# A change to a kernel

A Trainium2 kernel in raw Bass. Each change is traced through the code before it is run; then its result is given, and at the end why.

## The inputs

From the reference program:

~~~python
kernel_name = 'mk_dlrm_tower_d1_rec_r8_52bc2c'
~~~

The reference program's inputs, by name, type and shape:

~~~text
dense_ctx: float32 [2048, 16]
ids: int32 [2048, 32]
tbl_0: float32 [1250, 64]
tbl_1: float32 [1000, 64]
tbl_2: float32 [125000, 64]
tbl_3: float32 [1000, 64]
tbl_4: float32 [125000, 64]
tbl_5: float32 [1250, 64]
tbl_6: float32 [12500, 64]
tbl_7: float32 [125000, 64]
tbl_8: float32 [1000, 64]
tbl_9: float32 [1250, 64]
tbl_10: float32 [1250, 64]
tbl_11: float32 [12500, 64]
tbl_12: float32 [12500, 64]
tbl_13: float32 [1000, 64]
tbl_14: float32 [1250, 64]
tbl_15: float32 [12500, 64]
tbl_16: float32 [12500, 64]
tbl_17: float32 [1000, 64]
tbl_18: float32 [1000, 64]
tbl_19: float32 [12500, 64]
tbl_20: float32 [12500, 64]
tbl_21: float32 [1000, 64]
tbl_22: float32 [12500, 64]
tbl_23: float32 [1000, 64]
tbl_24: float32 [1250, 64]
tbl_25: float32 [1000, 64]
tbl_26: float32 [1250, 64]
tbl_27: float32 [1250, 64]
tbl_28: float32 [1000, 64]
tbl_29: float32 [1250, 64]
tbl_30: float32 [1000, 64]
tbl_31: float32 [1000, 64]
W_top1: float32 [544, 512]
b_top1: float32 [512]
W_top2: float32 [512, 256]
b_top2: float32 [256]
W_top3: float32 [256, 1]
L0_rec_kernels: float32 [496, 64, 64]
~~~

## The kernel

This version passes the check below.

~~~python
from contextlib import ExitStack
import concourse.bass as bass
from concourse import mybir
ALU = mybir.AluOpType
ACT = mybir.ActivationFunctionType
F32 = mybir.dt.float32
F32R = mybir.dt.float32r
I32 = mybir.dt.int32
P = 128
FEATURES = 32
D = 64
BATCH = 2048
DENSE = 16
H1 = 512
H2 = 256
CHUNK = 512
CHUNKS = BATCH // CHUNK
TILES = CHUNK // P
ROWS = FEATURES // 2
UNITS = [(m, a) for m in range(ROWS) for a in range(m + 1)]
NU = len(UNITS)
NB = NU // 2
LEFT = FEATURES - 1
KGROUPS = sum(2 * m + 1 for m in range(ROWS))
KBLOCK = 4
KBLOCKS = KGROUPS // KBLOCK
KCOLS = KBLOCK * P
KSLOTS = 4
GSLOTS = 4
XSLOTS = 4
TSLOTS = 3
PSLOTS = 4
AHEAD = 2
ZGROUPS = 64
ZBANKS = -(-2 * NU // ZGROUPS)
Z_LAST_ROWS = 2 * (2 * NU % ZGROUPS) // 4
PAIR_PAD = 32
def unit_at(m, a):
    return m * (m + 1) // 2 + a
def k_groups(u):
    m, a = UNITS[u]
    return [m * m + 2 * a] if a == m else [m * m + 2 * a, m * m + 2 * a + 1]
K_LAST_UNIT = [next(u for u in range(NU) if KBLOCK * b + KBLOCK - 1 in k_groups(u)) for b in range(KBLOCKS)]
TURN_AT = {unit_at(m, 0): m + AHEAD for m in range(ROWS - AHEAD)}
K_SPLIT_AT = {}
for _b in range(KSLOTS, KBLOCKS):
    K_SPLIT_AT.setdefault(K_LAST_UNIT[_b - KSLOTS] + 1, []).append(_b)
def wait(eng, sem, c, per_chunk, n):
    if isinstance(c, int) and c * per_chunk + n <= 0:
        return
    eng.wait_ge(sem, c * per_chunk + n)
def program(nc, ids, dense, tables, kg, w1, w2, columns, y):
    ctx = ExitStack()
    with ctx:
        def sb(name, shape, dt=F32):
            return ctx.enter_context(nc.sbuf_tensor(name, shape, dt))
        def sem(name):
            return ctx.enter_context(nc.semaphore(name))
        x_hi = sb("x_hi", [P, LEFT, CHUNK], F32R)
        x_lo = sb("x_lo", [P, LEFT, CHUNK], F32R)
        x_pair = sb("x_pair", [P, XSLOTS, CHUNK])
        x_rows = sb("x_rows", [P, GSLOTS, TILES, 2 * D])
        k_ring = sb("k_ring", [P, KSLOTS, KCOLS], F32R)
        product = sb("product", [P, PSLOTS, 2, CHUNK])
        w1_sb = sb("w1_sb", [P, ZBANKS, H1])
        w2_sb = sb("w2_sb", [P, H1 // P, H2])
        columns_sb = sb("columns_sb", [P, H1 // P + 2 * (H2 // P)])
        b1_sb, b2_sb, w3_sb = columns_sb[:, 0:4], columns_sb[:, 4:6], columns_sb[:, 6:8]
        z_sb = sb("z_sb", [P, ZBANKS, CHUNK])
        h1_sb = sb("h1_sb", [P, H1 // P, CHUNK])
        h2_sb = sb("h2_sb", [P, H2 // P, CHUNK])
        ident = sb("ident", [P, P])
        selector = sb("selector", [P, 62])
        ids_sb = sb("ids_sb", [P, FEATURES * TILES], I32)
        dense_sb = sb("dense_sb", [P, TILES, PAIR_PAD])
        k_raw = h1_sb
        y_sb = h1_sb[0:1, 0, :]
        ps_t = ctx.enter_context(nc.psum_tensor("ps_t", [P, 2 * TSLOTS, CHUNK], F32))
        ps_z = ctx.enter_context(nc.psum_tensor("ps_z", [P, CHUNK], F32))
        ps_x = ctx.enter_context(nc.psum_tensor("ps_x", [P, CHUNK], F32))
        k_store = nc.dram_tensor("k_store", (P, KGROUPS * P), F32, kind="Internal").ap()
        weights_in = sem("weights_in")
        ones_set = sem("ones_set")
        consts_set = sem("consts_set")
        selector_set = sem("selector_set")
        ids_in = sem("ids_in")
        dense_in = sem("dense_in")
        gathered = [sem(f"gathered{s}") for s in range(GSLOTS)]
        may_gather = sem("may_gather")
        turned = sem("turned")
        hi_ready = sem("hi_ready")
        lo_ready = sem("lo_ready")
        x_ready = sem("x_ready")
        pair_ready = sem("pair_ready")
        k_raw_in = [sem(f"k_raw_in{s}") for s in range(KSLOTS)]
        k_hi_ready = sem("k_hi_ready")
        k_split = sem("k_split")
        k_stored = [sem(f"k_stored{s}") for s in range(KSLOTS)]
        k_loaded = [sem(f"k_loaded{s}") for s in range(KSLOTS)]
        t_ready = sem("t_ready")
        product_ready = sem("product_ready")
        sums_done = sem("sums_done")
        dense_free = sem("dense_free")
        z_copied = sem("z_copied")
        h1_summed = sem("h1_summed")
        h1_ready = sem("h1_ready")
        h2_summed = sem("h2_summed")
        h2_ready = sem("h2_ready")
        y_summed = sem("y_summed")
        y_ready = sem("y_ready")
        y_stored = sem("y_stored")
        WEIGHTS = 3 * 16
        block = ctx.enter_context(nc.Block())
        @block.sync
        def _(sp):
            for b in range(KBLOCKS + 2):
                if b < KBLOCKS:
                    if b >= KSLOTS:
                        sp.wait_ge(k_split, b - KSLOTS + 1)
                    for half in range(2):
                        sp.dma_start(k_raw[half * D:half * D + D, b % KSLOTS, :],
                                     kg[:, b * KCOLS:(b + 1) * KCOLS]).then_inc(k_raw_in[b % KSLOTS], 16)
                if b == 1:
                    sp.dma_start(w1_sb[:], w1.rearrange("(k p) n -> p k n", p=P)).then_inc(weights_in, 16)
                    sp.dma_start(w2_sb[:], w2.rearrange("(k p) n -> p k n", p=P)).then_inc(weights_in, 16)
                    sp.dma_start(columns_sb[:], columns).then_inc(weights_in, 16)
                if b >= 2:
                    o = b - 2
                    sp.wait_ge(k_split, o + 1)
                    sp.dma_start(k_store[:, o * KCOLS:(o + 1) * KCOLS],
                                 k_ring[:, o % KSLOTS, :].bitcast(F32)).then_inc(k_stored[o % KSLOTS], 16)
            for s in range(KSLOTS):
                sp.wait_ge(k_stored[s], 16 * (KBLOCKS // KSLOTS))
            with sp.Fori(1, CHUNKS) as c:
                for b in range(KBLOCKS):
                    if b < KSLOTS:
                        wait(sp, t_ready, c - 1, NU, K_LAST_UNIT[KBLOCKS + b - KSLOTS] + 1)
                    else:
                        wait(sp, t_ready, c, NU, K_LAST_UNIT[b - KSLOTS] + 1)
                    sp.dma_start(k_ring[:, b % KSLOTS, :].bitcast(F32),
                                 k_store[:, b * KCOLS:(b + 1) * KCOLS]).then_inc(k_loaded[b % KSLOTS], 16)
        @block.gpsimd
        def _(pool):
            nc.gpsimd.memset(ident[:], 1.0).then_inc(ones_set, 1)
            pool.wait_ge(ones_set, 1)
            nc.gpsimd.affine_select(out=ident[:], in_=ident[:], compare_op=ALU.is_equal, fill=0.0, base=0,
                                    pattern=[[-1, P]], channel_multiplier=1).then_inc(consts_set, 1)
            pool.wait_ge(consts_set, 1)
            with pool.Fori(0, CHUNKS) as c:
                pool.dma_start(ids_sb[:], ids[bass.ds(c * P, P), :]).then_inc(ids_in, 16)
                pool.wait_ge(ids_in, c * 16 + 16)
                pool.sem_inc(may_gather, 1)
                for m in range(ROWS):
                    if m >= GSLOTS:
                        pool.wait_ge(turned, c * ROWS + m - GSLOTS + 1)
                        pool.sem_inc(may_gather, 1)
                    for f in (2 * m, 2 * m + 1):
                        for t in range(TILES):
                            n = f * TILES + t
                            at = (f % 2) * D
                            nc.gpsimd.indirect_dma_start(
                                x_rows[:, m % GSLOTS, t, at:at + D], None, tables[f],
                                bass.IndirectOffsetOnAxis(ap=ids_sb[:, n:n + 1], axis=0),
                            ).then_inc(gathered[m % GSLOTS], 16)
                pool.wait_ge(dense_free, c + 1)
                pool.dma_start(dense_sb[:, :, Z_LAST_ROWS:Z_LAST_ROWS + DENSE],
                               dense[bass.ds(c * P, P), :].rearrange("p (t k) -> p t k", k=DENSE),
                               ).then_inc(dense_in, 16)
                pool.wait_ge(turned, c * ROWS + ROWS)
        def chunk_tensor(pe, c, first):
            def turn(m):
                uses = ROWS // GSLOTS
                wait(pe, gathered[m % GSLOTS], c, 32 * TILES * uses, 32 * TILES * (m // GSLOTS + 1))
                wait(pe, pair_ready, c, ROWS, m)
                for t in range(TILES):
                    ins = pe.transpose(ps_x[:, t * P:(t + 1) * P], x_rows[:, m % GSLOTS, t, :], ident[:])
                ins.then_inc(turned, 1)
            def stage1(u):
                m, a = UNITS[u]
                if u >= TSLOTS:
                    wait(pe, product_ready, c, NU, u - TSLOTS + 1)
                elif u == 0 and not first:
                    wait(pe, product_ready, c, NU, 0)
                    wait(pe, h1_ready, c, H1 // P, 0)
                    wait(pe, h2_ready, c, H2 // P, 0)
                if a == m:
                    wait(pe, x_ready, c, LEFT, 2 * m + 1)
                elif a == m - 1:
                    wait(pe, x_ready, c, LEFT, 2 * m)
                for g, k in enumerate(k_groups(u)):
                    b, at = divmod(k, KBLOCK)
                    if at == 0:
                        if first:
                            pe.wait_ge(k_split, b + 1)
                        else:
                            wait(pe, k_loaded[b % KSLOTS], c - 1, 16 * (KBLOCKS // KSLOTS),
                                 16 * (b // KSLOTS + 1))
                    weights = k_ring[:, b % KSLOTS, at * P:(at + 1) * P]
                    bank = ps_t[:, 2 * (u % TSLOTS) + g, :]
                    pe.matmul(bank, weights, x_hi[:, 2 * a + g, :], start=True, stop=False)
                    ins = pe.matmul(bank, weights, x_lo[:, 2 * a + g, :], start=False, stop=True)
                ins.then_inc(t_ready, 1)
            def stage2(n):
                wait(pe, product_ready, c, NU, 2 * n + 2)
                bank, at = divmod(4 * n, ZGROUPS)
                if at == 0:
                    wait(pe, z_copied, c, ZBANKS, bank)
                    if n == 0 and not first:
                        wait(pe, y_ready, c, 1, 0)
                pair = at // 4
                for k in range(4):
                    u, g = 2 * n + k // 2, k % 2
                    m, a = UNITS[u]
                    moving = x_pair[:, m % XSLOTS, :] if a == m and g == 1 else product[:, u % PSLOTS, g, :]
                    ins = pe.matmul(ps_z[32 * k:32 * k + 32, :], selector[:, 30 - 2 * pair:62 - 2 * pair],
                                    moving, start=(pair == 0),
                                    stop=(pair == ZGROUPS // 4 - 1 or (n == NB - 1 and k > 0)))
                ins.then_inc(sums_done, 1)
            def mlp():
                wait(pe, dense_in, c, 16, 16)
                for t in range(TILES):
                    ins = pe.matmul(ps_z[0:32, t * P:(t + 1) * P], dense_sb[:, t, :], ident[:],
                                    start=False, stop=(t == TILES - 1))
                ins.then_inc(dense_free, 1)
                if first:
                    pe.wait_ge(weights_in, WEIGHTS)
                wait(pe, product_ready, c, NU, NU)
                for n in range(H1 // P):
                    for k in range(ZBANKS):
                        if n == 0:
                            wait(pe, z_copied, c, ZBANKS, k + 1)
                        ins = pe.matmul(ps_t[:, n, :], w1_sb[:, k, n * P:(n + 1) * P], z_sb[:, k, :],
                                        start=(k == 0), stop=(k == ZBANKS - 1))
                    ins.then_inc(h1_summed, 1)
                for n in range(H2 // P):
                    for k in range(H1 // P):
                        wait(pe, h1_ready, c, H1 // P, k + 1)
                        ins = pe.matmul(ps_t[:, H1 // P + n, :], w2_sb[:, k, n * P:(n + 1) * P],
                                        h1_sb[:, k, :], start=(k == 0), stop=(k == H1 // P - 1))
                    ins.then_inc(h2_summed, 1)
                for k in range(H2 // P):
                    wait(pe, h2_ready, c, H2 // P, k + 1)
                    ins = pe.matmul(ps_z[0:1, :], w3_sb[:, k:k + 1], h2_sb[:, k, :],
                                    start=(k == 0), stop=(k == H2 // P - 1))
                ins.then_inc(y_summed, 1)
            for m in range(AHEAD):
                turn(m)
            for u in range(NU):
                if u in TURN_AT:
                    turn(TURN_AT[u])
                stage1(u)
                if u % 2 == 1 and u >= 3:
                    stage2((u - 3) // 2)
            stage2(NB - 1)
            mlp()
        @block.tensor
        def _(pe):
            pe.wait_ge(consts_set, 1)
            pe.wait_ge(selector_set, 3)
            chunk_tensor(pe, 0, True)
            with pe.Fori(1, CHUNKS) as c:
                chunk_tensor(pe, c, False)
        def chunk_vector(dve, c, first):
            def split_x(m):
                for f in range(2 * m, min(2 * m + 2, LEFT)):
                    lanes = slice((f % 2) * D, (f % 2) * D + D)
                    wait(dve, hi_ready, c, LEFT, f + 1)
                    dve.tensor_tensor(x_lo[lanes, f, :], x_pair[lanes, m % XSLOTS, :], x_hi[lanes, f, :],
                                      ALU.subtract).then_inc(lo_ready, 1)
            def split_k(b):
                dve.wait_ge(k_hi_ready, b + 1)
                dve.tensor_tensor(k_ring[D:P, b % KSLOTS, :], k_raw[D:P, b % KSLOTS, :],
                                  k_ring[D:P, b % KSLOTS, :], ALU.subtract).then_inc(k_split, 1)
            def multiply(u):
                m, a = UNITS[u]
                wait(dve, t_ready, c, NU, u + 1)
                if a == 0:
                    wait(dve, pair_ready, c, ROWS, m + 1)
                if u >= PSLOTS:
                    wait(dve, sums_done, c, NB, (u - PSLOTS) // 2 + 1)
                elif u == 0 and not first:
                    wait(dve, sums_done, c, NB, 0)
                slot = 2 * (u % TSLOTS)
                right = x_pair[:, m % XSLOTS, :]
                if a == m:
                    ins = dve.tensor_tensor(product[:, u % PSLOTS, 0, :], ps_t[:, slot, :], right, ALU.mult)
                else:
                    ins = dve.tensor_tensor(product[:, u % PSLOTS, :, :], ps_t[:, slot:slot + 2, :],
                                            x_pair[:, m % XSLOTS:m % XSLOTS + 1, :].to_broadcast([P, 2, CHUNK]),
                                            ALU.mult)
                ins.then_inc(product_ready, 1)
            if first:
                for b in range(KSLOTS):
                    split_k(b)
            for m in range(AHEAD):
                split_x(m)
            for u in range(NU):
                multiply(u)
                if first:
                    for b in K_SPLIT_AT.get(u, []):
                        split_k(b)
                if u in TURN_AT:
                    split_x(TURN_AT[u])
        @block.vector
        def _(dve):
            dve.memset(selector[:], 0.0).then_inc(selector_set, 1)
            dve.memset(dense_sb[:], 0.0).then_inc(dense_free, 1)
            dve.wait_ge(selector_set, 1)
            dve.memset(selector[0:D, 30:31], 1.0).then_inc(selector_set, 1)
            dve.memset(selector[D:P, 31:32], 1.0).then_inc(selector_set, 1)
            chunk_vector(dve, 0, True)
            with dve.Fori(1, CHUNKS) as c:
                chunk_vector(dve, c, False)
        def chunk_scalar(act, c, first):
            def copy_x(m):
                wait(act, turned, c, ROWS, m + 1)
                if m >= XSLOTS:
                    last = unit_at(m - XSLOTS, m - XSLOTS)
                    wait(act, product_ready, c, NU, last + 1)
                    wait(act, sums_done, c, NB, last // 2 + 1)
                elif m == 0 and not first:
                    wait(act, product_ready, c, NU, 0)
                    wait(act, sums_done, c, NB, 0)
                pair = x_pair[:, m % XSLOTS, :]
                act.copy(pair, ps_x[:]).then_inc(pair_ready, 1)
                wait(act, pair_ready, c, ROWS, m + 1)
                features = range(2 * m, min(2 * m + 2, LEFT))
                own = [slice((f % 2) * D, (f % 2) * D + D) for f in features]
                other = [slice((1 - f % 2) * D, (1 - f % 2) * D + D) for f in features]
                for f, lanes in zip(features, own):
                    act.copy(x_hi[lanes, f, :], pair[lanes, :]).then_inc(hi_ready, 1)
                for f, lanes, far in zip(features, own, other):
                    act.copy(x_hi[far, f, :], pair[lanes, :])
                for f, lanes, far in zip(features, own, other):
                    wait(act, lo_ready, c, LEFT, f + 1)
                    act.copy(x_lo[far, f, :], x_lo[lanes, f, :]).then_inc(x_ready, 1)
            def round_k(b):
                wait(act, k_raw_in[b % KSLOTS], 0, 0, 32 * (b // KSLOTS + 1))
                if b >= KSLOTS:
                    act.wait_ge(t_ready, K_LAST_UNIT[b - KSLOTS] + 1)
                    act.wait_ge(k_stored[b % KSLOTS], 16 * (b // KSLOTS))
                act.copy(k_ring[:, b % KSLOTS, :], k_raw[:, b % KSLOTS, :]).then_inc(k_hi_ready, 1)
            def copy_z(k):
                if k < ZBANKS - 1:
                    wait(act, sums_done, c, NB, (k + 1) * ZGROUPS // 4)
                else:
                    wait(act, dense_free, c, 1, 2)
                act.copy(z_sb[:, k, :], ps_z[:]).then_inc(z_copied, 1)
            if first:
                for b in range(KSLOTS):
                    round_k(b)
            for m in range(AHEAD):
                copy_x(m)
            for u in range(NU):
                if first:
                    for b in K_SPLIT_AT.get(u, []):
                        round_k(b)
                if u in TURN_AT:
                    copy_x(TURN_AT[u])
                if u % (ZGROUPS // 2) == 2 and u > ZGROUPS // 2:
                    copy_z(u // (ZGROUPS // 2) - 1)
            copy_z(ZBANKS - 1)
            if first:
                act.wait_ge(weights_in, WEIGHTS)
            else:
                wait(act, y_stored, c, 16, 0)
            for n in range(H1 // P):
                wait(act, h1_summed, c, H1 // P, n + 1)
                act.activation(h1_sb[:, n, :], ps_t[:, n, :], ACT.Relu, bias=b1_sb[:, n:n + 1]).then_inc(h1_ready, 1)
            for n in range(H2 // P):
                wait(act, h2_summed, c, H2 // P, n + 1)
                act.activation(h2_sb[:, n, :], ps_t[:, H1 // P + n, :], ACT.Relu,
                               bias=b2_sb[:, n:n + 1]).then_inc(h2_ready, 1)
            wait(act, y_summed, c, 1, 1)
            act.copy(y_sb, ps_z[0:1, :]).then_inc(y_ready, 1)
            wait(act, y_ready, c, 1, 1)
            act.dma_start(y[:, bass.ds(c * CHUNK, CHUNK)], y_sb).then_inc(y_stored, 16)
        @block.scalar
        def _(act):
            chunk_scalar(act, 0, True)
            with act.Fori(1, CHUNKS) as c:
                chunk_scalar(act, c, False)
            act.wait_ge(y_stored, 16 * CHUNKS)
def pair_index(i, j):
    return i * (FEATURES - 1) - i * (i - 1) // 2 + j - i - 1
def kernel(**inputs):
    import numpy as np
    import concourse.bacc as bacc
    from concourse.bass_utils import run_bass_kernel_spmd
    k = np.asarray(inputs["L0_rec_kernels"])
    kg = np.zeros((D, KGROUPS, 2, D), k.dtype)
    w1 = np.asarray(inputs["W_top1"])
    w1_rows = np.zeros((ZBANKS * P, H1), w1.dtype)
    for u, (m, a) in enumerate(UNITS):
        for g in range(2):
            n = 2 * u + g
            row = (n // ZGROUPS) * P + (n % 4) * 32 + 2 * ((n % ZGROUPS) // 4)
            for half in range(2):
                i, j = 2 * a + g, 2 * m + half
                if a == m and g == 1:
                    w1_rows[row + half] = w1[j]
                elif i < j:
                    kg[:, k_groups(u)[g], half] = k[pair_index(i, j)]
                    w1_rows[row + half] = w1[FEATURES + pair_index(i, j)]
    dense_row = (ZBANKS - 1) * P + Z_LAST_ROWS
    w1_rows[dense_row:dense_row + DENSE] = w1[-DENSE:]
    ids = np.asarray(inputs["ids"]).reshape(CHUNKS, TILES, P, FEATURES).transpose(0, 2, 3, 1)
    dense = np.asarray(inputs["dense_ctx"]).reshape(CHUNKS, TILES, P, DENSE).transpose(0, 2, 1, 3)
    columns = np.concatenate([np.asarray(inputs[n]).reshape(-1, P) for n in ("b_top1", "b_top2", "W_top3")]).T
    arrays = {
        "ids": np.ascontiguousarray(ids).reshape(CHUNKS * P, FEATURES * TILES),
        "dense": np.ascontiguousarray(dense).reshape(CHUNKS * P, TILES * DENSE),
        "kg": kg.reshape(D, KGROUPS * P),
        "w1": w1_rows,
        "w2": np.asarray(inputs["W_top2"]),
        "columns": np.ascontiguousarray(columns),
    }
    for f in range(FEATURES):
        arrays[f"tbl_{f}"] = np.asarray(inputs[f"tbl_{f}"])
    nc = bacc.Bacc("TRN2", target_bir_lowering=False, num_devices=1)
    ap = {n: nc.dram_tensor(n, v.shape, mybir.dt.from_np(v.dtype), kind="ExternalInput").ap()
          for n, v in arrays.items()}
    y = nc.dram_tensor("y", (1, BATCH), F32, kind="ExternalOutput").ap()
    program(nc, ap["ids"], ap["dense"], [ap[f"tbl_{f}"] for f in range(FEATURES)], ap["kg"],
            ap["w1"], ap["w2"], ap["columns"], y)
    result = run_bass_kernel_spmd(nc, [arrays], core_ids=[0])
    return result.results[0]["y"].reshape(BATCH, 1)
~~~

## The check

Each version is built for the chip and then run in the instruction-level simulator with its race detector on. The run must end, and the outputs must be finite and agree with the reference within bounds. A version can fail by a data race, a semaphore race, a deadlock, NaN or inf, wrong values, a read of memory that it has not written, or a refusal by the build. The simulator fills memory that was never written with NaN and refuses most reads of bytes that still belong to an earlier tile.

## Change 1, to the kernel above

~~~diff
--- before.py
+++ after.py
@@ -30,7 +30,6 @@
 XSLOTS = 4
 TSLOTS = 3
 PSLOTS = 4
-AHEAD = 2
 ZGROUPS = 64
 ZBANKS = -(-2 * NU // ZGROUPS)
 Z_LAST_ROWS = 2 * (2 * NU % ZGROUPS) // 4
@@ -41,7 +40,26 @@
     m, a = UNITS[u]
     return [m * m + 2 * a] if a == m else [m * m + 2 * a, m * m + 2 * a + 1]
 K_LAST_UNIT = [next(u for u in range(NU) if KBLOCK * b + KBLOCK - 1 in k_groups(u)) for b in range(KBLOCKS)]
-TURN_AT = {unit_at(m, 0): m + AHEAD for m in range(ROWS - AHEAD)}
+MLP_STEPS = ("h1 first", "h1 second", "h2", "y")
+MLP_AT = {0: "h1 first", 2: "h1 second", 6: "h2", 9: "y"}
+def chunk_order(first):
+    order = [("turn", 0)] if first else [("turn", 0), ("turn", 1)]
+    for u, (m, a) in enumerate(UNITS):
+        if first:
+            turn = m + 1 if a == max(0, m - 3) else ROWS
+        else:
+            turn = m + 2 if a == 0 else ROWS
+            if u in MLP_AT:
+                order.append(("mlp", MLP_AT[u]))
+        if turn < ROWS:
+            order.append(("turn", turn))
+        order.append(("unit", u))
+        if u % 2 == 1 and u >= 3:
+            order.append(("sum", (u - 3) // 2))
+    return order + [("sum", NB - 1), ("dense", 0)]
+def psum_slots(first):
+    users = [e for e in chunk_order(first) if e[0] in ("unit", "mlp")]
+    return {e: (n % TSLOTS, users[n - TSLOTS] if n >= TSLOTS else None) for n, e in enumerate(users)}
 K_SPLIT_AT = {}
 for _b in range(KSLOTS, KBLOCKS):
     K_SPLIT_AT.setdefault(K_LAST_UNIT[_b - KSLOTS] + 1, []).append(_b)
@@ -168,6 +186,7 @@
                                ).then_inc(dense_in, 16)
                 pool.wait_ge(turned, c * ROWS + ROWS)
         def chunk_tensor(pe, c, first):
+            slots = psum_slots(first)
             def turn(m):
                 uses = ROWS // GSLOTS
                 wait(pe, gathered[m % GSLOTS], c, 32 * TILES * uses, 32 * TILES * (m // GSLOTS + 1))
@@ -175,14 +194,24 @@
                 for t in range(TILES):
                     ins = pe.transpose(ps_x[:, t * P:(t + 1) * P], x_rows[:, m % GSLOTS, t, :], ident[:])
                 ins.then_inc(turned, 1)
+            def slot_free(user):
+                slot, before = slots[user]
+                if before is None:
+                    wait(pe, product_ready, c, NU, 0)
+                elif before[0] == "unit":
+                    wait(pe, product_ready, c, NU, before[1] + 1)
+                elif before[1] == "h1 first":
+                    wait(pe, h1_ready, c, H1 // P, 2 - H1 // P)
+                elif before[1] == "h1 second":
+                    wait(pe, h1_ready, c, H1 // P, 0)
+                elif before[1] == "h2":
+                    wait(pe, h2_ready, c, H2 // P, 0)
+                else:
+                    wait(pe, y_ready, c, 1, 0)
+                return slot
             def stage1(u):
                 m, a = UNITS[u]
-                if u >= TSLOTS:
-                    wait(pe, product_ready, c, NU, u - TSLOTS + 1)
-                elif u == 0 and not first:
-                    wait(pe, product_ready, c, NU, 0)
-                    wait(pe, h1_ready, c, H1 // P, 0)
-                    wait(pe, h2_ready, c, H2 // P, 0)
+                slot = slot_free(("unit", u))
                 if a == m:
                     wait(pe, x_ready, c, LEFT, 2 * m + 1)
                 elif a == m - 1:
@@ -196,7 +225,7 @@
                             wait(pe, k_loaded[b % KSLOTS], c - 1, 16 * (KBLOCKS // KSLOTS),
                                  16 * (b // KSLOTS + 1))
                     weights = k_ring[:, b % KSLOTS, at * P:(at + 1) * P]
-                    bank = ps_t[:, 2 * (u % TSLOTS) + g, :]
+                    bank = ps_t[:, 2 * slot + g, :]
                     pe.matmul(bank, weights, x_hi[:, 2 * a + g, :], start=True, stop=False)
                     ins = pe.matmul(bank, weights, x_lo[:, 2 * a + g, :], start=False, stop=True)
                 ins.then_inc(t_ready, 1)
@@ -205,8 +234,6 @@
                 bank, at = divmod(4 * n, ZGROUPS)
                 if at == 0:
                     wait(pe, z_copied, c, ZBANKS, bank)
-                    if n == 0 and not first:
-                        wait(pe, y_ready, c, 1, 0)
                 pair = at // 4
                 for k in range(4):
                     u, g = 2 * n + k // 2, k % 2
@@ -216,51 +243,62 @@
                                     moving, start=(pair == 0),
                                     stop=(pair == ZGROUPS // 4 - 1 or (n == NB - 1 and k > 0)))
                 ins.then_inc(sums_done, 1)
-            def mlp():
+            def add_dense():
                 wait(pe, dense_in, c, 16, 16)
                 for t in range(TILES):
                     ins = pe.matmul(ps_z[0:32, t * P:(t + 1) * P], dense_sb[:, t, :], ident[:],
                                     start=False, stop=(t == TILES - 1))
                 ins.then_inc(dense_free, 1)
-                if first:
-                    pe.wait_ge(weights_in, WEIGHTS)
-                wait(pe, product_ready, c, NU, NU)
-                for n in range(H1 // P):
+            for what, n in chunk_order(first):
+                if what == "turn":
+                    turn(n)
+                elif what == "unit":
+                    stage1(n)
+                elif what == "sum":
+                    stage2(n)
+                elif what == "mlp":
+                    mlp_tensor(pe, c - 1, n, slot_free((what, n)))
+                else:
+                    add_dense()
+        def mlp_tensor(pe, c, step, slot):
+            if step in ("h1 first", "h1 second"):
+                for bank in range(2):
+                    n = bank + 2 * (step == "h1 second")
                     for k in range(ZBANKS):
                         if n == 0:
                             wait(pe, z_copied, c, ZBANKS, k + 1)
-                        ins = pe.matmul(ps_t[:, n, :], w1_sb[:, k, n * P:(n + 1) * P], z_sb[:, k, :],
-                                        start=(k == 0), stop=(k == ZBANKS - 1))
+                        ins = pe.matmul(ps_t[:, 2 * slot + bank, :], w1_sb[:, k, n * P:(n + 1) * P],
+                                        z_sb[:, k, :], start=(k == 0), stop=(k == ZBANKS - 1))
                     ins.then_inc(h1_summed, 1)
+            elif step == "h2":
                 for n in range(H2 // P):
                     for k in range(H1 // P):
-                        wait(pe, h1_ready, c, H1 // P, k + 1)
-                        ins = pe.matmul(ps_t[:, H1 // P + n, :], w2_sb[:, k, n * P:(n + 1) * P],
+                        if n == 0:
+                            wait(pe, h1_ready, c, H1 // P, k + 1)
+                        ins = pe.matmul(ps_t[:, 2 * slot + n, :], w2_sb[:, k, n * P:(n + 1) * P],
                                         h1_sb[:, k, :], start=(k == 0), stop=(k == H1 // P - 1))
                     ins.then_inc(h2_summed, 1)
+            else:
                 for k in range(H2 // P):
                     wait(pe, h2_ready, c, H2 // P, k + 1)
-                    ins = pe.matmul(ps_z[0:1, :], w3_sb[:, k:k + 1], h2_sb[:, k, :],
+                    ins = pe.matmul(ps_t[0:1, 2 * slot, :], w3_sb[:, k:k + 1], h2_sb[:, k, :],
                                     start=(k == 0), stop=(k == H2 // P - 1))
                 ins.then_inc(y_summed, 1)
-            for m in range(AHEAD):
-                turn(m)
-            for u in range(NU):
-                if u in TURN_AT:
-                    turn(TURN_AT[u])
-                stage1(u)
-                if u % 2 == 1 and u >= 3:
-                    stage2((u - 3) // 2)
-            stage2(NB - 1)
-            mlp()
         @block.tensor
         def _(pe):
             pe.wait_ge(consts_set, 1)
             pe.wait_ge(selector_set, 3)
             chunk_tensor(pe, 0, True)
+            pe.wait_ge(weights_in, WEIGHTS)
             with pe.Fori(1, CHUNKS) as c:
                 chunk_tensor(pe, c, False)
+            pe.wait_ge(product_ready, CHUNKS * NU)
+            for slot, step in enumerate(MLP_STEPS):
+                if slot >= TSLOTS:
+                    pe.wait_ge(h1_ready, CHUNKS * (H1 // P))
+                mlp_tensor(pe, CHUNKS - 1, step, slot % TSLOTS)
         def chunk_vector(dve, c, first):
+            slots = psum_slots(first)
             def split_x(m):
                 for f in range(2 * m, min(2 * m + 2, LEFT)):
                     lanes = slice((f % 2) * D, (f % 2) * D + D)
@@ -280,7 +318,7 @@
                     wait(dve, sums_done, c, NB, (u - PSLOTS) // 2 + 1)
                 elif u == 0 and not first:
                     wait(dve, sums_done, c, NB, 0)
-                slot = 2 * (u % TSLOTS)
+                slot = 2 * slots[("unit", u)][0]
                 right = x_pair[:, m % XSLOTS, :]
                 if a == m:
                     ins = dve.tensor_tensor(product[:, u % PSLOTS, 0, :], ps_t[:, slot, :], right, ALU.mult)
@@ -292,15 +330,18 @@
             if first:
                 for b in range(KSLOTS):
                     split_k(b)
-            for m in range(AHEAD):
-                split_x(m)
-            for u in range(NU):
-                multiply(u)
-                if first:
-                    for b in K_SPLIT_AT.get(u, []):
-                        split_k(b)
-                if u in TURN_AT:
-                    split_x(TURN_AT[u])
+            turned_pairs = []
+            for what, n in chunk_order(first):
+                if what == "unit":
+                    multiply(n)
+                    if first:
+                        for b in K_SPLIT_AT.get(n, []):
+                            split_k(b)
+                if what in ("unit", "mlp"):
+                    while turned_pairs:
+                        split_x(turned_pairs.pop(0))
+                if what == "turn":
+                    turned_pairs.append(n)
         @block.vector
         def _(dve):
             dve.memset(selector[:], 0.0).then_inc(selector_set, 1)
@@ -312,6 +353,7 @@
             with dve.Fori(1, CHUNKS) as c:
                 chunk_vector(dve, c, False)
         def chunk_scalar(act, c, first):
+            slots = psum_slots(first)
             def copy_x(m):
                 wait(act, turned, c, ROWS, m + 1)
                 if m >= XSLOTS:
@@ -349,37 +391,45 @@
             if first:
                 for b in range(KSLOTS):
                     round_k(b)
-            for m in range(AHEAD):
-                copy_x(m)
-            for u in range(NU):
-                if first:
-                    for b in K_SPLIT_AT.get(u, []):
+            for what, n in chunk_order(first):
+                if what == "turn":
+                    copy_x(n)
+                elif what == "unit" and first:
+                    for b in K_SPLIT_AT.get(n, []):
                         round_k(b)
-                if u in TURN_AT:
-                    copy_x(TURN_AT[u])
-                if u % (ZGROUPS // 2) == 2 and u > ZGROUPS // 2:
-                    copy_z(u // (ZGROUPS // 2) - 1)
-            copy_z(ZBANKS - 1)
-            if first:
-                act.wait_ge(weights_in, WEIGHTS)
+                elif what == "sum" and (n + 1) % (ZGROUPS // 4) == 0:
+                    copy_z((n + 1) // (ZGROUPS // 4) - 1)
+                elif what == "mlp":
+                    mlp_scalar(act, c - 1, n, slots[(what, n)][0])
+                elif what == "dense":
+                    copy_z(ZBANKS - 1)
+        def mlp_scalar(act, c, step, slot):
+            if step in ("h1 first", "h1 second"):
+                if step == "h1 first":
+                    wait(act, y_stored, c, 16, 0)
+                for bank in range(2):
+                    n = bank + 2 * (step == "h1 second")
+                    wait(act, h1_summed, c, H1 // P, n + 1)
+                    act.activation(h1_sb[:, n, :], ps_t[:, 2 * slot + bank, :], ACT.Relu,
+                                   bias=b1_sb[:, n:n + 1]).then_inc(h1_ready, 1)
+            elif step == "h2":
+                for n in range(H2 // P):
+                    wait(act, h2_summed, c, H2 // P, n + 1)
+                    act.activation(h2_sb[:, n, :], ps_t[:, 2 * slot + n, :], ACT.Relu,
+                                   bias=b2_sb[:, n:n + 1]).then_inc(h2_ready, 1)
             else:
-                wait(act, y_stored, c, 16, 0)
-            for n in range(H1 // P):
-                wait(act, h1_summed, c, H1 // P, n + 1)
-                act.activation(h1_sb[:, n, :], ps_t[:, n, :], ACT.Relu, bias=b1_sb[:, n:n + 1]).then_inc(h1_ready, 1)
-            for n in range(H2 // P):
-                wait(act, h2_summed, c, H2 // P, n + 1)
-                act.activation(h2_sb[:, n, :], ps_t[:, H1 // P + n, :], ACT.Relu,
-                               bias=b2_sb[:, n:n + 1]).then_inc(h2_ready, 1)
-            wait(act, y_summed, c, 1, 1)
-            act.copy(y_sb, ps_z[0:1, :]).then_inc(y_ready, 1)
-            wait(act, y_ready, c, 1, 1)
-            act.dma_start(y[:, bass.ds(c * CHUNK, CHUNK)], y_sb).then_inc(y_stored, 16)
+                wait(act, y_summed, c, 1, 1)
+                act.copy(y_sb, ps_t[0:1, 2 * slot, :]).then_inc(y_ready, 1)
+                wait(act, y_ready, c, 1, 1)
+                act.dma_start(y[:, bass.ds(c * CHUNK, CHUNK)], y_sb).then_inc(y_stored, 16)
         @block.scalar
         def _(act):
             chunk_scalar(act, 0, True)
+            act.wait_ge(weights_in, WEIGHTS)
             with act.Fori(1, CHUNKS) as c:
                 chunk_scalar(act, c, False)
+            for slot, step in enumerate(MLP_STEPS):
+                mlp_scalar(act, CHUNKS - 1, step, slot % TSLOTS)
             act.wait_ge(y_stored, 16 * CHUNKS)
 def pair_index(i, j):
     return i * (FEATURES - 1) - i * (i - 1) // 2 + j - i - 1
~~~

### Trace

1. Hunks in order.
   - Constants: `AHEAD` and `TURN_AT` go; `MLP_AT`, `chunk_order` and `psum_slots` arrive.
   - PE: `slot_free` replaces the waits in `stage1`, and the bank becomes `2 * slot + g` of `ps_t`.
   - `stage2` loses its `y_ready` wait.
   - `mlp` is split into `add_dense` and `mlp_tensor`. The latter runs for chunk c-1 inside chunk c, and y moves from `ps_z` to `ps_t`.
   - PE block: a `weights_in` wait and a tail with the four steps.
   - DVE: `multiply` takes its slot from the table. The up-front `split_x` calls become a list, `turned_pairs`.
   - ACT: the loop follows `chunk_order`, and `mlp_scalar` writes `h1_sb`, `h2_sb` and `y_sb`.

2. Constants: ROWS = 16, NU = 136, NB = 68, LEFT = 31, ZBANKS = 5. The removed names have no remaining use. `mlp_tensor` and `mlp_scalar` are defined in `program` before the blocks call them, so no name is missing.

3. The first chunk's order. `chunk_order(True)` starts with `("turn", 0)`. At u=0, (m, a) = (0, 0), `a == max(0, m - 3)` holds, so turn = 1. The list begins turn 0, turn 1, unit 0. At u=1, (1, 0), it adds turn 2, unit 1. At (4, 1) = unit 11 it adds turn 5. At m=15 turn is 16 and is dropped. All 16 turns occur once.
   The later order begins turn 0, turn 1, mlp "h1 first", turn 2, unit 0, turn 3, unit 1, mlp "h1 second", unit 2.

4. PSUM slots in later chunks. User numbers: h1 first 0, u0 1, u1 2, h1 second 3, u2 4, u3 5, u4 6, u5 7, h2 8, u6 9, u7 10, u8 11, y 12, u9 13, u10 14, u11 15.
   - h1 second reuses slot 0 after h1 first and waits `h1_ready` >= 4c - 2, which is 4(c-1) + 2, both first-half activations.
   - u4 waits `h1_ready` >= 4c.
   - u8 takes slot 2 after h2 and waits `h2_ready` >= 2c.
   - u11 takes slot 0 after y and waits `y_ready` >= c.
   - The first three users wait `product_ready` >= 136c, so all multiplies of the last chunk have read `ps_t`.
   Could a producer overwrite an unread bank? Each reuse names the previous reader, so this closes.

5. The delayed MLP's operands. `z_sb[:, 0]` is rewritten by `copy_z(0)` after `sums_done` >= 68c + 16. Sum 15 is issued on PE after unit 33, past the h1 matmuls at u=0 and u=2. The Trainium skill states that matmuls start and complete in program order, so the old reads are finished. `ps_z` sum 0 waits `z_copied` >= 5c, and y no longer lives there, so the lost `y_ready` wait on it is covered.

6. `h1_sb` aliases `k_raw` and `y_sb`. The first ACT write of `h1_sb` now comes in chunk 1, after all `round_k` copies on ACT; it waits `h1_summed`, and the preceding `product_ready` >= 136 wait implies DVE's split reads, since every `split_k` precedes some later multiply that PE awaits. `y_stored` >= 16c', with c' the previous chunk, guards the DMA's read of `y_sb`. This closes as well.

7. x_pair reuse. `copy_x(5)` in chunk 0 sits before unit 11 and waits `last` = unit_at(1, 1) = 2, that is `product_ready` >= 3 and `sums_done` >= 2. Sum 1 is issued after unit 5, earlier on PE. In later chunks `copy_x(4)` sits at unit 3 and waits `sums_done` >= 68c + 1, from sum 0 after unit 3. Unit 3 is (2, 0) and needs no `x_ready` of pair 4. Neither place closes a cycle.

8. DVE's new order, by hand for chunk 0. After `split_k(0..3)`, the loop meets ("turn", 0): `turned_pairs.append(n)` gives [0]. ("turn", 1) gives [0, 1]. ("unit", 0) enters `if what == "unit": multiply(n)` first; only afterwards does `while turned_pairs: split_x(turned_pairs.pop(0))` run. The replaced code ran `split_x(0)` and `split_x(1)` before any multiply. Does `multiply(0)` need something that `split_x(0)` supplies?
   - DVE: `multiply(0)` does `wait(dve, t_ready, c, NU, u + 1)`, which is `t_ready` >= 1. The helper skips only totals <= 0, so the wait is real.
   - PE: `t_ready` is incremented only by `stage1`. `stage1(0)` has a == m and does `wait(pe, x_ready, c, LEFT, 2 * m + 1)`, which is `x_ready` >= 1.
   - ACT: `x_ready` is incremented only by `act.copy(x_lo[far, f, :], x_lo[lanes, f, :])`, preceded by `wait(act, lo_ready, c, LEFT, f + 1)`, which is `lo_ready` >= 1 for f = 0.
   - DVE: `lo_ready` is incremented only inside `split_x`, and the first call stands behind `multiply(0)` in the same stream.
   The cycle is DVE, PE, ACT, DVE, with `t_ready`, `x_ready` and `lo_ready` all at 0.

9. Can anything break the cycle? `first` is True, so no ("mlp", ...) entry exists that would drain the list before unit 0. In later chunks "h1 first" at u=0 drains [0, 1] before unit 0, so only chunk 0 is affected. The Trainium skill describes VectorE's queue as strict FIFO, so the wait of `multiply(0)` holds `split_x(0)` behind it.

10. Is the state actually reached? The first gathers for slot 0 need `ids_in`. `turn(0)` waits `gathered[0]` >= 128 (2 features times 4 tiles times 16), which arrives. `copy_x(0)` writes `x_pair`, raises `pair_ready` to 1 and `hi_ready` to 2, and then stops on `lo_ready`. `turn(1)` passes with `pair_ready` >= 1. PE stops in `stage1(0)`; SP stops at block 4's successor stores waiting on further `k_split`. None of these accesses is new or out of order relative to its waits, so no race or bad read is met beforehand.

11. Forecast weighing: slots, z, h1 and y accesses close in steps 4 to 7. The one fault is the order of `multiply(0)` before `split_x(0)` in chunk 0. It is independent of timing and is met before the first product. The run is expected to stop with the engines waiting on one another.

Verdict before the run: it deadlocks (chance of passing: 2 in 100).

### Result

The version deadlocked.

~~~text
DeadlockException: Deadlock detected!
simulate(): machine quiescent with 17 timeline(s) still parked — deadlock:
  core 0 I-1127: parked on SemWait { wait: SyncWait { sync_type: semaphore, id: 114, ant_name: Some("x_ready"), wait_mode: sem_ge_imm, wait_value: Some(1), wait_reg: None }, receive_overhead_ns: 12 }
  core 0 I-4060: parked on SemWait { wait: SyncWait { sync_type: semaphore, id: 130, ant_name: Some("t_ready"), wait_mode: sem_ge_imm, wait_value: Some(1), wait_reg: None }, receive_overhead_ns: 11 }
  core 0 I-5675: parked on SemWait { wait: SyncWait { sync_type: semaphore, id: 113, ant_name: Some("lo_ready"), wait_mode: sem_ge_imm, wait_value: Some(1), wait_reg: None }, receive_overhead_ns: 8 }
[cut]
~~~

## Trying a fix

Step 8 found it: `x_ready` >= 1, `t_ready` >= 1 and `lo_ready` >= 1 are its three waits. A repair must drain pairs 0 and 1 before `multiply(0)`. At unit 3, `split_k(4)` likewise precedes `split_x(3)`, while ACT has `copy_x(3)` before `round_k(4)`; it needs reordering too.

~~~diff
--- before.py
+++ after.py
@@ -334,11 +334,14 @@
             for what, n in chunk_order(first):
                 if what == "unit":
+                    if first and n == 0:
+                        while turned_pairs:
+                            split_x(turned_pairs.pop(0))
                     multiply(n)
-                    if first:
-                        for b in K_SPLIT_AT.get(n, []):
-                            split_k(b)
                 if what in ("unit", "mlp"):
                     while turned_pairs:
                         split_x(turned_pairs.pop(0))
+                if what == "unit" and first:
+                    for b in K_SPLIT_AT.get(n, []):
+                        split_k(b)
                 if what == "turn":
                     turned_pairs.append(n)
~~~

`split_x(0)` now supplies `lo_ready` before `multiply(0)` waits. At unit 3, DVE runs `split_x(3)` and then `split_k(4)`, matching ACT's `copy_x(3)` and then `round_k(4)`. The later `split_k` calls still come well before their blocks' first use. Semaphore totals and buffers are unchanged. The remaining risk is a race in the delayed MLP that the stop at unit 0 hid; its waits appear to close, so a pass is likely. Chance of passing: 88 in 100.

The patched version passed the check.

The run confirms that both orders together end the deadlock and that chunks 1 to 3 pass; the patched version was not run on a chip. The reordering of `split_k` was not tested alone.

"must drain pairs 0 and 1" is too strong: only `split_x(0)` has to precede `multiply(0)`. Draining pair 1 there makes `multiply(0)` wait for `copy_x(1)` to raise `hi_ready`, which the product does not need. For the second cycle, calling `round_k` before `copy_x` on ACT wherever both fall at one unit would, by the code, also serve.

## Why change 1 failed

No wait on an in-order engine may need, directly or through other engines, an instruction that stands behind it on that same engine. Here `multiply(0)` waited for `t_ready`, which through PE and ACT needed the `split_x(0)` behind it. The rule comes from the code, with the Trainium skill's strict FIFO for ScalarE and VectorE. Before the change, `for m in range(AHEAD): split_x(m)` stood ahead of every multiply.

Where two helpers fall at one unit, their orders on the two engines must not close such a cycle. `copy_x` waits for `split_x`, and `split_k` waits for `round_k`, so `copy_x` before `round_k` on ACT does not go with `split_k` before `split_x` on DVE. The passing kernel ran the K helper before the pair helper on both ACT and DVE; the change turned the order round on ACT alone.

A chip would hang too, because no other instruction raises these semaphores.

The trace in hindsight. The forecast was right, and step 8 decided it.

Step 11 is false in "The one fault is the order of `multiply(0)` before `split_x(0)`". By the code a second cycle stands at unit 3, between `split_k(4)` and `split_x(3)`; the failing run stopped before it. The same two orders meet again at units 17, 32, 51, 74 and 101, and the patch mends them all.

Step 10 is false in "SP stops at block 4's successor stores". `split_k(0..3)` brings `k_split` to 4, so SP stops at the store of block 4 itself (b = 6, o = 4), which waits `k_split` >= 5.

The result settles the doubt of step 9: nothing breaks the cycle in chunk 0. The failing run did not reach the later chunks of steps 4 to 7; the patched version ran them and passed.

To carry over. When a rewrite drives several in-order engines from one shared event list, compare the order of helper calls on each engine at the first unit and at every unit where two kinds of helper coincide, and follow each wait through the other engines to see that it does not lead back to a call behind it.
